# A change to a kernel

A Trainium2 kernel in raw Bass. Each change is traced through the code before it is run; then its result is given, and at the end why.

## The inputs

From the reference program:

~~~python
kernel_name = 'mk_conv_seq_d2_conv_nchw384_r4_236d52'
~~~

The reference program's inputs, by name, type and shape:

~~~text
x: float32 [32, 96, 16, 16]
L0_conv_qkv_w: float32 [96, 288]
L0_conv_qkv_b: float32 [288]
L0_conv_proj_w: float32 [96, 96]
L0_conv_proj_b: float32 [96]
L0_conv_rel_bias: float32 [225, 12]
L0_conv_norm1_g: float32 [96]
L0_conv_norm1_b: float32 [96]
L0_conv_norm2_g: float32 [96]
L0_conv_norm2_b: float32 [96]
L0_conv_fc1_w: float32 [96, 384]
L0_conv_fc1_b: float32 [384]
L0_conv_fc2_w: float32 [384, 96]
L0_conv_fc2_b: float32 [96]
L1_conv_ln_g: float32 [96, 16, 16]
L1_conv_ln_b: float32 [96, 16, 16]
L1_conv_wq_p: float32 [8, 12, 12]
L1_conv_bq_p: float32 [8, 12]
L1_conv_wq_d: float32 [96, 1, 3, 3]
L1_conv_bq_d: float32 [96]
L1_conv_wk_p: float32 [8, 12, 12]
L1_conv_bk_p: float32 [8, 12]
L1_conv_wk_d: float32 [96, 1, 3, 3]
L1_conv_bk_d: float32 [96]
L1_conv_wv_p: float32 [8, 12, 12]
L1_conv_bv_p: float32 [8, 12]
L1_conv_wv_d: float32 [96, 1, 3, 3]
L1_conv_bv_d: float32 [96]
L1_conv_alpha: float32 [8]
L1_conv_w_f: float32 [96, 96]
L1_conv_b_f: float32 [96]
~~~

## The kernel

This version passes the check below. Parts that the changes do not touch are left out, as marked.

~~~python
from contextlib import ExitStack
import numpy as np
import concourse.bass as bass
from concourse import mybir
ALU = mybir.AluOpType
ACT = mybir.ActivationFunctionType
AX_X = mybir.AxisListType.X
F32 = mybir.dt.float32
B, C, H, W = 32, 96, 16, 16
N = H * W
HEADS, HD = 12, 8
WS, SS = 8, 4
WN = WS * WS
GROUP = 4
NG = HEADS // GROUP
PAIRS = 2
HP = HEADS // 2
SC = HEADS * WN
VC = HD + 1
HID = 4 * C
HT = HID // 128
REL = 2 * WS - 1
NH2, HC = 8, 12
HALF_C = C // 2
TILE_HEADS = 4
ROUNDS = NH2 // TILE_HEADS
EPS = 1e-5
SCALE = HD ** -0.5
PADW = W + 2
SIDE = 3
TAPS = SIDE * SIDE
STACK = SIDE * HC + SIDE + 1
PATCH = (H - 1) * PADW + W
CHUNK = 2 * N
# ... lines 35 to 38 left out
def need(engine, semaphore, count):
    if isinstance(count, int) and count <= 0:
        return
    engine.wait_ge(semaphore, count)
def led_image_loop(engine, step):
# ... lines 44 to 47 left out
    image_loop(engine, step, tail=2)
    step(B, B // 2, 0)
def image_loop(engine, step, tail=1, lead=1, between=None, start=0):
    for half in range(lead):
        for par in range(2):
            if half * 2 + par >= start:
                step(half * 2 + par, half, par)
        if between:
            between(half)
    with engine.Fori(lead, B // 2 - tail) as i:
        step(i * 2, i, 0)
        step(i * 2 + 1, i, 1)
    for half in range(B // 2 - tail, B // 2):
        step(half * 2, half, 0)
        step(half * 2 + 1, half, 1)
def real(t):
    return not isinstance(t, int) or 0 <= t < B
def up_to(t):
    return min(t + 1, B) if isinstance(t, int) else t + 1
def past(t):
    return isinstance(t, int) and t >= B
def fill(nc, free, square, count):
    for _ in range(count):
        nc.tensor.matmul(free, square, square, start=True, stop=True, skip_group_check=True)
def is_image(t, other):
    return isinstance(t, int) and t == other
def build(nc, a):
    ctx = ExitStack()
    with ctx:
        def sb(name, shape, dt=F32):
            return ctx.enter_context(nc.sbuf_tensor(name, shape, dt))
        def sem(name):
            return ctx.enter_context(nc.semaphore(name))
        stream = sb("stream", [C, B * N])
        ident = sb("ident", [128, 128])
# ... lines 83 to 89 stand in the diff
            ("final", [C, 128]), ("final_b", [C, 1]), ("alpha", [C, 1]))}
        weights_in = sem("weights_in")
        zeroed_final = sem("zeroed_final")
        with ExitStack() as p1:
            window_attention(nc, p1, a, sem, stream, ident, center, average, w, weights_in, zeroed_final)
# ... lines 95 to 101 stand in the diff
    return ap.rearrange("p (r c) -> p r c", c=width)
def shifted(ap, p):
    rows = grid(ap)
    if p == 0:
        return rows[:, :, SS:SS + WS]
    wrapped = rows[:, :, WS + SS:W]
    return bass.AP(wrapped.tensor, wrapped.offset, [*wrapped.ap[:-1], [-(WS + SS), 2], [1, SS]])
def window_rows(ap, p):
    return ap.rearrange("p (r c) -> p r c", c=WS) if p == 0 else ap.rearrange("p (r b c) -> p r b c", b=2, c=SS)
def weight_loads(a, w):
    def column(name, k=0, n=C):
        return a[name][k * n:(k + 1) * n].rearrange("(c a) -> c a", a=1)
# ... lines 114 to 120 stand in the diff
        (w["ln_b"][:, :], a["L1_conv_ln_b"].rearrange("c h w -> c (h w)")),
        *((w["final"][:, 64 * r:64 * r + HALF_C], a["L1_conv_w_f"][:, r * HALF_C:(r + 1) * HALF_C]) for r in range(2)),
        (w["final_b"][:, :], column("L1_conv_b_f")),
    ]
    loads += [(w["fc1_b"][:, k:k + 1], column("L0_conv_fc1_b", k, 128)) for k in range(HT)]
    for k, n in enumerate("qkv"):
        loads += [
            (w["point"][:, k, :], a[f"L1_conv_w{n}_p"].rearrange("h o c -> (h o) c")),
            (w["point_b"][:, k:k + 1], a[f"L1_conv_b{n}_p"].rearrange("h (c a) -> (h c) a", a=1)),
            (w["taps"][:, k, :], a[f"L1_conv_w{n}_d"].rearrange("c a i j -> c (a i j)")),
            (w["taps_b"][:, k:k + 1], a[f"L1_conv_b{n}_d"].rearrange("(c a) -> c a", a=1)),
        ]
    loads += [(w["alpha"][h * HC:(h + 1) * HC, :],
               a["L1_conv_alpha"][h:h + 1].rearrange("(b a) -> b a", a=1).to_broadcast((HC, 1))) for h in range(NH2)]
    return loads
def window_attention(nc, ctx, a, sem, stream, ident, center, average, w_late, weights_in, zeroed_final):
    def sb(name, shape, dt=F32):
        return ctx.enter_context(nc.sbuf_tensor(name, shape, dt))
    def bank(name, count=1):
        return ctx.enter_context(nc.psum_tensor(name, [128, count, 512], F32))
    head_mask = sb("head_mask", [C, GROUP])
    shift_mask = sb("shift_mask", [128, PAIRS, WN])
    rel_rows = sb("rel_rows", [128, WN, HEADS])
    bias = sb("bias", [128, PAIRS, SC])
# ... lines 145 to 154 left out
    token_stats = sb("token_stats", [128, 2, 6])
    spread = sb("spread", [128, 2, 2])
    log_var = sb("log_var", [128, 2])
    eps = sb("eps", [128, 1])
    rstd = sb("rstd", [128, 2])
    scaled = sb("scaled", [128, 2, C])
    x_now = sb("x_now", [C, 2, N])
    normed = sb("normed", [C, N])
    q_sb = sb("q_sb", [C, N])
    k_blocks = sb("k_blocks", [C, GROUP, N])
# ... lines 165 to 189 left out
    set_up = sem("set_up")
    bias_set = sem("bias_set")
    pe_set = sem("pe_set")
    folded = sem("folded")
# ... lines 194 to 205 left out
    block = ctx.enter_context(nc.Block())
    @block.sync
    def _(sp):
        def column(name):
            return a[name].rearrange("(c a) -> c a", a=1)
        first = ((center[:, :], a["c_center"]), (w_in[:, :], a["L0_conv_qkv_w"]),
# ... lines 212 to 220 left out
        def load(t, par):
            need(sp, s["tokens_ready"], t - 1)
            image = x[bass.ds(t, 1)].rearrange("a c h w -> c (a h w)")
            sp.dma_start(x_now[:, par, 0:N - SS * W], image[:, SS * W:N]).then_inc(x_now_in[par], 16)
            sp.dma_start(x_now[:, par, N - SS * W:N], image[:, 0:SS * W]).then_inc(x_now_in[par], 16)
        def load_stream(t):
# ... lines 227 to 229 left out
            at = t * N
            sp.dma_start(stream[:, at:at + N - SS * W], image[:, SS * W:N]).then_inc(stream_in[par], 16)
            sp.dma_start(stream[:, at + N - SS * W:at + N], image[:, 0:SS * W]).then_inc(stream_in[par], 16)
        load(0, 0)
        sp.dma_start(ident[:, :], a["c_ident"]).then_inc(turning_in, 16)
        for dst, src in first:
            sp.dma_start(dst, src).then_inc(consts_in, 16)
        load(1, 1)
        for dst, src in second:
            sp.dma_start(dst, src).then_inc(second_in, 16)
# ... lines 240 to 243 left out
        sp.wait_ge(zeroed_final, 1)
        for t in range(4, B):
            load(t, t % 2)
            load_stream(t - 2)
            for dst, src in late[2 * (t - 4):2 * (t - 3)]:
                sp.dma_start(dst, src).then_inc(weights_in, 16)
        load_stream(B - 2)
        load_stream(B - 1)
        sp.wait_ge(weights_in, 16 * len(late))
    @block.gpsimd
    def _(pool):
        nc.gpsimd.memset(eps[:, :], EPS).then_inc(zeroed, 1)
        table = a["L0_conv_rel_bias"]
        for upper in range(2):
            for y in range(WS):
                runs = bass.AP(table.tensor, y * REL * HEADS, [[HEADS, WS], [REL * HEADS, WS], [1, WS * HEADS]])
                at = upper * WN + y * WS
# ... lines 261 to 271 left out
        for p in range(PAIRS):
            nc.gpsimd.tensor_tensor(bias[:, p, :].rearrange("p (h m) -> p h m", m=WN),
                                    rel_rows[:, ::-1, :].rearrange("p m h -> p h m"),
                                    shift_mask[:, p, :].unsqueeze(1).to_broadcast((128, HEADS, WN)),
                                    ALU.add).then_inc(bias_set, 1)
# ... lines 277 to 282 left out
        def step(t, half, par):
            subtract_peak(t, 0, par)
            subtract_peak(t, 1, par)
        image_loop(pool, step)
    @block.scalar
    def _(act):
        def inverse_deviation(t):
            act.wait_ge(s["spread_ready"], (t + 1) * 2)
            need(act, s["rstd_ready"], t)
            nc.scalar.activation(log_var[:, :], spread[:, :, 1], ACT.Ln, bias=eps[:, 0:1]).then_inc(s["log_ready"], 1)
            act.wait_ge(s["log_ready"], t + 1)
            need(act, s["scaled_ready"], t * 2)
            nc.scalar.activation(rstd[:, :], log_var[:, :], ACT.Exp, scale=-0.5).then_inc(s["rstd_ready"], 1)
        def scale(t):
            act.wait_ge(s["rstd_ready"], t + 1)
            need(act, s["turned_back"], t)
            for h in range(2):
                nc.scalar.activation(scaled[:, h, :], ps_tokens[:, h, :], ACT.Copy,
                                     scale=rstd[:, h:h + 1]).then_inc(s["scaled_ready"], 1)
        def copy_normed(t):
            act.wait_ge(s["turned_back"], t + 1)
            need(act, s["v_ready"], t)
            for p in range(PAIRS):
                nc.scalar.copy(window_rows(normed[:, p * 2 * WN:(p + 1) * 2 * WN], p),
                               shifted(ps_scaled, p)).then_inc(s["normed_ready"], 1)
# ... lines 308 to 313 left out
        def copy_v(t, par):
# ... lines 315 to 318 left out
            for e in range(2):
                half = slice(64 * e, 64 * e + 64)
# ... lines 321 to 336 left out
        def step(t, half, par):
            if real(t):
                copy_ot(t, 0, par)
            if real(t + 1):
                exponent(t + 1, 0, 1 - par)
            if real(t + 2):
                copy_q(t + 2)
            if real(t + 3):
                inverse_deviation(t + 3)
                scale(t + 3)
            if real(t + 1):
                copy_turned(t + 1, 0)
            if real(t):
                copy_ot(t, 1, par)
            if real(t + 1):
                exponent(t + 1, 1, 1 - par)
            if real(t + 3):
                copy_normed(t + 3)
            if real(t + 2):
                copy_v(t + 2, par)
            if real(t + 1):
                copy_turned(t + 1, 1)
        led_image_loop(act, step)
    @block.vector
    def _(dve):
# ... lines 362 to 365 left out
        def measure(t):
            dve.wait_ge(s["tokens_ready"], t + 1)
            need(dve, s["spread_ready"], t * 2)
            for h in range(2):
                nc.vector.bn_stats(token_stats[:, h, :], ps_tokens[:, h, :]).then_inc(s["stats_ready"], 1)
# ... lines 371 to 409 left out
        def add_residual(t, half, par):
            dve.wait_ge(stream_in[1 - par], half * 32 if par == 0 else (half + 1) * 32)
            dve.wait_ge(s["proj_ready"], t + 1)
            dst = stream[:, bass.ds(t * N, N)]
            nc.vector.scalar_tensor_tensor(out=dst, in0=ps_proj, scalar=b_proj[:, 0:1], in1=dst,
                                           op0=ALU.add, op1=ALU.add).then_inc(s["residual_done"], 1)
        def prepare():
# ... lines 417 to 420 left out
            nc.vector.tensor_tensor(b_k[:, :], ps_out[0:C, 0, 1:2], cols[:, 3:4], ALU.add).then_inc(set_up, 1)
            nc.vector.tensor_tensor(b_v[:, :], ps_out[0:C, 0, 2:3], cols[:, 4:5], ALU.add).then_inc(set_up, 1)
            dve.wait_ge(set_up, 3)
            nc.vector.tensor_scalar(b_q[:, :], b_q[:, :], SCALE, None, ALU.mult).then_inc(set_up, 1)
            dve.wait_ge(folded, 1)
            nc.vector.tensor_copy(w_qkv[:, :], ps_folded).then_inc(centred, 1)
        def step(t, half, par):
            if real(t + 3):
                gather_spread()
            if is_image(t, -3):
                prepare()
            if real(t + 2):
                copy_k(t + 2)
            if real(t):
                weigh_heads(t, 1)
            if real(t - 1):
                add_residual(t - 1, half, par)
            if real(t + 2):
                add_bias(t + 2, 0, par)
                find_peak(t + 2, 0, par)
            if real(t + 1):
                weigh_heads(t + 1, 0)
            if real(t + 2):
                add_bias(t + 2, 1, par)
            if real(t + 4):
                measure(t + 4)
                await_stats(t + 4)
            if real(t + 2):
                find_peak(t + 2, 1, par)
# ... lines 450 to 452 left out
    def _(pe):
        def fold_q_k_v():
            pe.wait_ge(consts_in, 16 * FIRST)
            for k in range(3):
                nc.tensor.matmul(ps_out[0:C, 0, k:k + 1], w_in[:, k * C:(k + 1) * C], cols[:, 1:2],
                                 start=True, stop=True, skip_group_check=True).then_inc(pe_set, 1)
        def fold_v():
            pe.wait_ge(second_in, 16 * SECOND)
            pe.wait_ge(set_up, 4)
            nc.tensor.matmul(ps_out[0:C, 0, 0:1], w_proj[:, :], b_v[:, 0:1], start=True, stop=True).then_inc(pe_set, 1)
        def fold_mean():
            pe.wait_ge(set_up, 1)
            nc.tensor.matmul(ps_folded, center[:, :], w_gained[:, :], start=True, stop=True).then_inc(folded, 1)
        def turn_tokens(t, half, par):
            pe.wait_ge(x_now_in[par], (half + 1) * 32)
            need(pe, s["scaled_ready"], t * 2)
            need(pe, s["normed_ready"], t * PAIRS)
            for h in range(2):
                mm = nc.tensor.transpose(ps_tokens[:, h, :], x_now[:, par, h * 128:(h + 1) * 128], ident[0:C, 0:C])
            mm.then_inc(s["tokens_ready"], 1)
        def turn_back(t):
            pe.wait_ge(s["scaled_ready"], (t + 1) * 2)
            for h in range(2):
                mm = nc.tensor.transpose(ps_scaled[:, h * 128:(h + 1) * 128], scaled[:, h, :], ident[:, :])
            mm.then_inc(s["turned_back"], 1)
        def make_q_and_k(t):
            if is_image(t, 0):
                pe.wait_ge(centred, 1)
            pe.wait_ge(s["normed_ready"], (t + 1) * PAIRS)
            need(pe, s["biased"], t * 2)
            nc.tensor.matmul(ps_q, w_qkv[:, 0:C], normed[:, :], start=True, stop=True,
                             skip_group_check=True).then_inc(s["q_ready"], 1)
            nc.tensor.matmul(ps_k, w_qkv[:, C:2 * C], normed[:, :], start=True, stop=True,
                             skip_group_check=True).then_inc(s["k_ready"], 1)
        def make_v(t):
            need(pe, s["residual_done"], t - 2)
            heads = w_qkv[:, 2 * C:3 * C].rearrange("c (q e d) -> c q e d", e=2, d=HD)
            for window in range(2 * PAIRS):
                for e in range(2):
                    mm = nc.tensor.matmul(ps_v[64 * e:64 * e + 64, window, :, :], normed[:, window * WN:(window + 1) * WN],
                                          heads[:, :, e, :], start=True, stop=True, skip_group_check=True)
            mm.then_inc(s["v_ready"], 1)
        def score(t, p):
# ... lines 496 to 499 left out
            for g in range(NG):
                ch = slice(32 * g, 32 * g + 32)
                for w in range(2):
                    tokens = slice((2 * p + w) * WN, (2 * p + w + 1) * WN)
                    q, k = q_sb[ch, tokens], k_blocks[ch, :, tokens]
                    mm = nc.tensor.matmul(ps_scores[64 * w:64 * w + 64, g, 0:GROUP * WN], q, k, start=True, stop=True,
                                          skip_group_check=True)
            mm.then_inc(s["scores_ready"], 1)
        def turn(t, p, par):
# ... lines 509 to 511 left out
            for q in range(HP):
                mm = nc.tensor.transpose(ps_turned[:, q * 128:(q + 1) * 128],
                                         scores[:, par, p, q * 128:(q + 1) * 128], ident[:, :])
            mm.then_inc(s["turned"], 1)
        def weigh(t, p, par):
            u = t * 2 + p
            if is_image(u, 0):
                pe.wait_ge(set_up, 6)
# ... lines 520 to 522 left out
            for q in range(HP):
                for top in range(2):
                    mm = nc.tensor.matmul(ps_out[64 * top:64 * top + 64, 0, q * 2 * VC:(q + 3) * 2 * VC],
# ... lines 526 to 528 left out
            mm.then_inc(s["pv_ready"], 1)
        def turn_heads(t, p):
            u = t * 2 + p
            pe.wait_ge(s["heads_ready"], u + 1)
            nc.tensor.transpose(ps_ot, heads_out[:, :], ident[:, :]).then_inc(s["ot_ready"], 1)
# ... lines 534 to 539 left out
        def step(t, half, par):
            last = is_image(t, B - 1)
            free = ps_a[0:C, 0, 0:C] if last else ps_probs[0:C, 0, 0:C]
# ... lines 543 to 548 left out
            if last:
                fill(nc, free, blank[:, :], 3)
            if real(t):
                weigh(t, 1, par)
            if last:
                fill(nc, free, blank[:, :], 4)
            if real(t + 1):
                turn(t + 1, 0, 1 - par)
            if is_image(t, -2):
                fill(nc, free, blank[:, :], 10)
            if real(t + 2):
                score(t + 2, 0)
            if is_image(t, -2):
# ... lines 562 to 564 left out
            if last:
                fill(nc, free, blank[:, :], 3)
            if is_image(t, -3):
                fill(nc, free, blank[:, :], 8)
            if real(t + 3):
                turn_back(t + 3)
            if real(t + 2):
                make_v(t + 2)
            if real(t + 1):
                weigh(t + 1, 0, 1 - par)
            if is_image(t, -2):
                fill(nc, free, blank[:, :], 4)
            if real(t + 2):
                score(t + 2, 1)
            if real(t + 4):
                turn_tokens(t + 4, half + 2, par)
            if is_image(t, -3):
                fold_q_k_v()
                fold_mean()
                fill(nc, free, blank[:, :], 6)
            if is_image(t, -2):
                fill(nc, free, blank[:, :], 6)
            if real(t + 1):
                turn(t + 1, 1, 1 - par)
        pe.wait_ge(blanked, 1)
# ... lines 590 to 728 stand in the diff
    for t in range(SLOTS):
        step(t, 0, t)
    with engine.Fori(1, B // SLOTS - 2) as i:
        for slot in range(SLOTS):
            step(i * SLOTS + slot, i, slot)
    for t in range(B - 2 * SLOTS, B):
        step(t, t // SLOTS, t % SLOTS)
def channel_attention(nc, ctx, sem, stream, mixed, stats, ident, average, w, stack_ones, out):
    def sb(name, shape, dt=F32):
        return ctx.enter_context(nc.sbuf_tensor(name, shape, dt))
    def bank(name, count=1):
        return ctx.enter_context(nc.psum_tensor(name, [128, count, 512], F32))
    moments = sb("moments", [C, B, 2])
    mean2 = sb("mean2", [C, B, 2])
    mean = sb("mean", [C, B])
    spread2 = sb("spread2", [C, B, 2])
    log_var = sb("log_var3", [C, B])
    eps = sb("eps3", [C, 1])
    products = sb("products", [C, 3, SIDE, 128])
    conv_w = sb("conv_w", [128, 2, SIDE, TILE_HEADS, 32])
    final_w = sb("final_w", [128, C])
# ... lines 750 to 752 left out
    x_gained = sb("x_gained", [C, N])
    x_pad = sb("x_pad", [C, SLOTS, PADW, PADW])
    x_stack = sb("x_stack", [128, SLOTS, TILE_HEADS, ROWS])
    qk_sb = sb("qk_sb", [128, ROUNDS, N])
    v_sb = sb("v_sb", [128, 2, ROUNDS, N])
    tokens = sb("tokens", [128, 2, ROUNDS, 128])
# ... lines 759 to 763 left out
    av_sb = sb("av_sb", [128, N])
    y_sb = sb("y_sb", [C, 2, N])
    padded_x = nc.dram_tensor("padded_x", (B, C, PADW * PADW), F32, kind="Internal").ap()
    ps_qk_banks = bank("ps_qk", ROUNDS)
    ps_v_banks = bank("ps_v3", ROUNDS)
    ps_qk, ps_v = ps_qk_banks[:, :, 0:N], ps_v_banks[:, :, 0:N]
# ... lines 770 to 772 left out
    ps_av = bank("ps_av")[:, 0, 0:N]
    ps_y_bank = bank("ps_y3")
    ps_y = ps_y_bank[0:C, 0, 0:N]
# ... lines 776 to 801 left out
    def pads_zeroed(engine):
        engine.wait_ge(zeroed, ZEROED)
    def gather(engine, t, lap, slot, half, landed):
        need(engine, s["v_ready"], t - SLOTS + 1)
        engine.wait_ge(written[slot], (lap + 1) * 16)
        image = padded_x[bass.ds(t, 1)]
        for i in range(SIDE):
            rows = bass.AP(image.tensor, image.offset + half * TILE_HEADS * HC * PADW * PADW + i * PADW,
                           [[PADW * PADW, HC], [HC * PADW * PADW, TILE_HEADS], [1, ROWS]])
            engine.dma_start(x_stack[64 * half + i * HC:64 * half + (i + 1) * HC, slot, :, :], rows).then_inc(landed[slot], 16)
    block = ctx.enter_context(nc.Block())
    @block.sync
    def _(sp):
        for half in range(ROUNDS):
            sp.dma_start(x_stack[64 * half + SIDE * HC:64 * half + STACK, :, :, :].rearrange("p b h m -> p (b h) m"),
                         stack_ones[:, 0, 0:1, :].to_broadcast((SIDE + 1, SLOTS * TILE_HEADS, ROWS))).then_inc(ones_in, 16)
        pads_zeroed(sp)
        def write(t, slot):
            sp.wait_ge(s["x_padded"], t + 1)
            sp.dma_start(padded_x[bass.ds(t, 1)].rearrange("a p m -> (a p) m"), x_pad[:, slot, :, :].rearrange("p r c -> p (r c)")).then_inc(written[slot], 16)
        def store(t, par):
            sp.wait_ge(s["y_ready"], t + 1)
            sp.dma_start(out[bass.ds(t, 1)].rearrange("a c h w -> c (a h w)"), y_sb[:, par, :]).then_inc(out_done[par], 16)
# ... lines 825 to 828 left out
        def step(t, lap, slot):
            if not past(t + SLOTS):
                gather(sp, t + SLOTS, lap + 1, slot, 0, stacked_sp)
            if not is_image(t, 0):
                store(t - 1, 1 - slot % 2)
            if not past(t + AHEAD):
                write(t + AHEAD, (slot + AHEAD) % SLOTS)
        lap_loop(sp, step)
        store(B - 1, 1)
        for par in range(2):
            sp.wait_ge(out_done[par], 16 * (B // 2))
    @block.gpsimd
    def _(pool):
        nc.gpsimd.memset(products[:, :, :, :], 0.0).then_inc(products_zeroed, 1)
        nc.gpsimd.memset(conv_w[:, :, :, :, :], 0.0).then_inc(zeroed, 1)
        nc.gpsimd.memset(eps[:, :], EPS).then_inc(zeroed, 1)
        nc.gpsimd.memset(x_pad[:, :, :, :], 0.0).then_inc(zeroed, 1)
        nc.gpsimd.memset(attn[:, :, :], 0.0).then_inc(zeroed, 1)
        nc.gpsimd.memset(own_head[:, :], 0.0).then_inc(zeroed, 1)
        pool.wait_ge(zeroed, 5)
        for k in range(TILE_HEADS):
            nc.gpsimd.memset(own_head[32 * k:32 * k + 32, k:k + 1], 1.0).then_inc(zeroed, 1)
        for t in range(SLOTS):
            gather(pool, t, 0, t, 1, stacked_pool)
        def step(t, lap, slot):
            if not past(t + SLOTS):
                gather(pool, t + SLOTS, lap + 1, slot, 1, stacked_pool)
        lap_loop(pool, step)
    @block.scalar
    def _(act):
# ... lines 859 to 861 left out
        nc.scalar.activation(log_var[:, :], spread2[:, :, 0], ACT.Ln, scale=0.5, bias=eps[:, 0:1]).then_inc(log_set, 1)
        act.wait_ge(log_set, 1)
        nc.scalar.activation(moments[:, :, 0], log_var[:, :], ACT.Exp, scale=-0.5).then_inc(rstd_set, 1)
        act.wait_ge(moments_set, 8)
        act.wait_ge(rstd_set, 1)
        def take_moment(t, par):
            need(act, s["normed"], t - 1)
            nc.scalar.copy(moment[:, par, :], moments[:, bass.ds(t, 1), :].rearrange("p a b -> p (a b)")).then_inc(s["moment_ready"], 1)
        def pad_x(t, lap, slot):
            act.wait_ge(s["normed"], t + 1)
            need(act, written[slot], lap * 16)
            nc.scalar.copy(x_pad[:, slot, 1:H + 1, 1:W + 1], grid(mixed[:, bass.ds(t * N, N)])).then_inc(s["x_padded"], 1)
        def copy_qk(t):
            act.wait_ge(s["qk_ready"], t + 1)
            need(act, s["tok_ready"], t)
            nc.scalar.copy(qk_sb[:, :, :], ps_qk).then_inc(s["qk_copied"], 1)
        def copy_v(t, par):
            act.wait_ge(s["v_ready"], t + 1)
            need(act, s["av_ready"], t - 1)
            nc.scalar.copy(v_sb[:, par, :, :], ps_v).then_inc(s["v_copied"], 1)
        def exponent(t):
            act.wait_ge(s["shifted"], t + 1)
            nc.scalar.activation(logits[:, :, :], logits[:, :, :], ACT.Exp).then_inc(s["exp_ready"], 1)
        def copy_av(t):
            act.wait_ge(s["av_ready"], t + 1)
            need(act, s["final_ready"], t)
            nc.scalar.copy(av_sb[:, :], ps_av).then_inc(s["av_copied"], 1)
# ... lines 889 to 892 left out
        for place, kind in enumerate((1, 0, 2)):
            act.wait_ge(weights_turned, SIDE * (kind + 1))
            for half in range(ROUNDS):
                rows, heads = slice(64 * half, 64 * half + STACK), slice(half * HALF_C, (half + 1) * HALF_C)
# ... lines 897 to 907 left out
        def step(t, lap, slot):
            if not is_image(t, 0):
                copy_av(t - 1)
            if not past(t + 1):
                copy_qk(t + 1)
            exponent(t)
            if not past(t + AHEAD + 1):
                take_moment(t + AHEAD + 1, (slot + AHEAD + 1) % 2)
            if not past(t + 1):
                copy_v(t + 1, 1 - slot % 2)
            if not past(t + AHEAD):
                pad_x(t + AHEAD, lap + (slot + AHEAD) // SLOTS, (slot + AHEAD) % SLOTS)
# ... lines 920 to 922 left out
    def _(dve):
# ... lines 924 to 951 left out
        def copy_tokens(t):
            dve.wait_ge(s["tok_ready"], t + 1)
            need(dve, s["gram_ready"], t)
            nc.vector.tensor_copy(tokens[:, :, :, :], ps_tok).then_inc(s["tok_copied"], 1)
# ... lines 956 to 988 left out
        for k in range(3):
            taps = w["taps"][:, k, :].rearrange("p (i j) -> p j i", i=SIDE)
            for half in range(ROUNDS):
                at = 64 * half
# ... lines 993 to 1005 left out
        def step(t, lap, slot):
            copy_tokens(t)
            if not past(t + AHEAD):
                take_gain(t + AHEAD, (slot + AHEAD) % 2)
            shift_logits(t)
            if not past(t + AHEAD):
                take_offset(t + AHEAD, (slot + AHEAD) % 2)
            normalise(t)
            if not is_image(t, 0):
                finish(t - 1, lap * 2 + (slot // 2 if slot % 2 else slot // 2 - 1), 1 - slot % 2)
# ... lines 1016 to 1018 left out
    def _(pe):
# ... lines 1020 to 1036 left out
        def convolve(t, slot, kind, ps, ready):
            for j in range(SIDE):
                for r in range(ROUNDS):
                    rows = slice(64 * r, 64 * r + STACK)
                    for k in range(TILE_HEADS):
                        mm = nc.tensor.matmul(ps[32 * k:32 * k + 32, r, :], conv_w[rows, kind, j, k, :],
# ... lines 1043 to 1049 left out
        def turn_tokens(t):
            pe.wait_ge(s["qk_copied"], t + 1)
            need(pe, s["tok_copied"], t)
            for n in range(2):
                for r in range(ROUNDS):
                    mm = nc.tensor.transpose(ps_tok[:, n, r, :], qk_sb[:, r, n * 128:(n + 1) * 128], ident[:, :])
            mm.then_inc(s["tok_ready"], 1)
        def gram(t):
            pe.wait_ge(s["tok_copied"], t + 1)
            need(pe, s["shifted"], t)
            for r in range(ROUNDS):
                for n in range(2):
                    for k in range(TILE_HEADS):
                        mm = nc.tensor.matmul(ps_gram[32 * k:32 * k + 32, r, :], tokens[:, n, r, 32 * k:32 * k + 32],
# ... lines 1064 to 1079 left out
        def step(t, lap, slot):
            turn_tokens(t)
            if not past(t + 1):
                await_taps(t + 1, lap + (slot + 1) // SLOTS, (slot + 1) % SLOTS)
            if not is_image(t, 0):
                attend(t - 1, 1 - slot % 2)
            if not past(t + 1):
                convolve(t + 1, (slot + 1) % SLOTS, 0, ps_qk, s["qk_ready"])
                pe.wait_ge(s["v_copied"], t + 1)
            gram(t)
            if not past(t + 1):
                convolve(t + 1, (slot + 1) % SLOTS, 1, ps_v, s["v_ready"])
            if not is_image(t, 0):
                finalise(t - 1)
# ... lines 1094 to 1139 left out
~~~

## The check

Each version is built for the chip and then run in the instruction-level simulator with its race detector on. The run must end, and the outputs must be finite and agree with the reference within bounds. A version can fail by a data race, a semaphore race, a deadlock, NaN or inf, wrong values, a read of memory that it has not written, or a refusal by the build. The simulator fills memory that was never written with NaN and refuses most reads of bytes that still belong to an earlier tile. The race detector takes semaphore waits and drains, with what follows from them, as order. Queue order serves between TensorE's matmuls and transposes, except in the row-tile case below; on another engine it does not order a compute instruction's write after an earlier compute instruction's read, whatever the distance. It also counts as data races, when nothing orders them, two engines on one PSUM bank and 32-partition quadrant, reads included; two matmuls from different row tiles of one tiling mode into one bank and quadrant; and two Pool instructions in which different Q7 cores both read or both write the same 16 partitions, the cores being counted from each operand's start partition. A wait on an engine's compute instruction covers its earlier compute instructions. Most reads of SBUF or PSUM bytes last written under another tensor's name are refused, padding included.

## Change 1, to the kernel above

~~~diff
--- before.py
+++ after.py
@@ -83,7 +83,7 @@
         center = sb("center", [C, C])
         average = sb("average", [C, C])
         w = {name: sb(name, shape) for name, shape in (
-            ("fc1", [C, HID]), ("fc2", [128, HT, C]), ("fc1_b", [128, HT]), ("fc2_b", [C, 1]),
+            ("fc1", [C, HID]), ("fc2", [128, HT, C]), ("fc1_b", [128, HT]), ("fc2_b", [128, C // 32]),
             ("norm2_g", [C, 1]), ("norm2_b", [C, 1]),
             ("ln_g", [C, N]), ("ln_b", [C, N]),
             ("point", [C, 3, HC]), ("point_b", [C, 3]), ("taps", [C, 3, TAPS]), ("taps_b", [C, 3]),
@@ -95,7 +95,7 @@
         mixed = sb("mixed", [C, B * N])
         stats = sb("stats", [C, B, 6])
         with ExitStack() as p2:
-            mlp(nc, p2, sem, stream, mixed, stats, center, average, w)
+            mlp(nc, p2, sem, stream, mixed, stats, ident, center, average, w)
         with ExitStack() as p3:
             channel_attention(nc, p3, sem, stream, mixed, stats, ident, average, w, a["c_stack_ones"], a["out"])
 def grid(ap, width=W):
@@ -114,7 +114,7 @@
     loads = [
         (w["fc1"][:, :], a["L0_conv_fc1_w"]),
         (w["fc2"][:, :, :], a["L0_conv_fc2_w"].rearrange("(k p) c -> p k c", p=128)),
-        (w["fc2_b"][:, :], column("L0_conv_fc2_b")),
+        *((w["fc2_b"][32 * r:32 * r + 32, k:k + 1], column("L0_conv_fc2_b", k, 32)) for r in range(4) for k in range(C // 32)),
         (w["norm2_g"][:, :], column("L0_conv_norm2_g")),
         (w["norm2_b"][:, :], column("L0_conv_norm2_b")),
         (w["ln_g"][:, :], a["L1_conv_ln_g"].rearrange("c h w -> c (h w)")),
@@ -590,139 +590,293 @@
         fill(nc, ps_probs[0:C, 0, 0:C], blank[:, :], 10)
         pe.wait_ge(turning_in, 16)
         led_image_loop(pe, step)
-def chunk_loop(engine, n, step):
-    step(0, 0, 0)
-    step(1, 0, 1)
-    with engine.Fori(1, n // 2 - 1) as i:
-        step(i * 2, i, 0)
-        step(i * 2 + 1, i, 1)
-    step(n - 2, n // 2 - 1, 0)
-    step(n - 1, n // 2 - 1, 1)
-def mlp(nc, ctx, sem, stream, mixed, stats, center, average, w):
-    CHUNKS = B * N // CHUNK
-    HALVES = 2
+def mlp(nc, ctx, sem, stream, mixed, stats, ident, center, average, w):
+    ROWS4 = 4
+    SLICES = C // 32
+    GROUPS = B * N // (CHUNK * ROWS4)
+    BLOCKS = CHUNK // 128
+    IMAGES = ROWS4 * CHUNK // N
+    PARTS = 16 * ROWS4 * SLICES
     def sb(name, shape, dt=F32):
         return ctx.enter_context(nc.sbuf_tensor(name, shape, dt))
-    fc1 = sb("fc1_scaled", [C, HID])
+    fc1_gained = sb("fc1_gained", [C, HID])
+    fc1 = sb("fc1_sliced", [128, SLICES, HID])
     fc1_b = sb("fc1_b_folded", [128, HT])
-    squares = sb("squares2", [C, 2, CHUNK])
-    log_var = sb("log_var2", [C, 2, CHUNK])
-    rstd = sb("rstd2", [C, 2, CHUNK])
-    eps = sb("eps2", [C, 1])
-    hidden = sb("hidden", [128, 2, HT, CHUNK])
-    ps_hidden = ctx.enter_context(nc.psum_tensor("ps_hidden", [128, 2 * HT, CHUNK], F32))
+    token_stats = sb("token_stats2", [128, 2, BLOCKS, 6])
+    spread = sb("spread_mlp", [128, ROWS4, BLOCKS, 2])
+    eps = sb("eps2", [128, 1])
+    log_var = sb("log_var2", [128, ROWS4, BLOCKS])
+    rstd = sb("rstd2", [128, ROWS4, BLOCKS])
+    tokens = sb("tokens2", [128, ROWS4, BLOCKS, C])
+    scaled = sb("scaled2", [128, BLOCKS, SLICES, ROWS4, 32])
+    normed = sb("normed2", [128, SLICES, CHUNK])
+    x_sliced = sb("x_sliced", [128, 2, SLICES, CHUNK])
+    y_sliced = sb("y_sliced", [128, 2, SLICES, CHUNK])
+    hidden = sb("hidden", [128, 2, ROWS4, HT, CHUNK])
+    ps_hidden = ctx.enter_context(nc.psum_tensor("ps_hidden", [128, ROWS4, CHUNK], F32))
     ps_y = ctx.enter_context(nc.psum_tensor("ps_y", [128, 2, CHUNK], F32))
-    ps_centred = ps_y[0:C, :, :]
-    ps_var = ps_hidden[:, 2 * HT - 2:2 * HT, :]
+    ps_turn = ctx.enter_context(nc.psum_tensor("ps_turn", [128, 2, CHUNK], F32))
+    ps_fold = (ps_y[:, 0, 0:HID], ps_y[:, 1, 0:HID], ps_turn[:, 0, 0:HID])
+    ps_fold_b = ps_turn[:, 1, 0:HT]
     eps_set = sem("eps_set")
-    set_up = sem("set_up_mlp")
-    pe_set = sem("pe_set_mlp")
+    gained = sem("gained_mlp")
+    folded = sem("folded_mlp")
+    fold_copied = sem("fold_copied_mlp")
+    bias_set = sem("bias_set_mlp")
+    x_in = [sem("x_in0"), sem("x_in1")]
+    y_out = [sem("y_out0"), sem("y_out1")]
     s = {n: sem(n + "_2") for n in (
-        "centred_ready", "squares_ready", "centred_copied", "var_ready", "log_ready", "rstd_ready", "normed_ready",
-        "hidden_ready", "gelu_ready", "y_ready", "mixed_ready", "stats_ready")}
+        "tokens_ready", "stats_ready", "spread_ready", "tokens_copied", "log_ready", "rstd_ready", "scaled_ready", "turned_ready", "normed_ready",
+        "hidden_ready", "gelu_ready", "y_ready", "mixed_ready", "moments_ready")}
+    def tokens_home(k):
+        return (ps_hidden[:, k, :] if k < ROWS4 else ps_turn[:, k % 2, :])[:, 0:BLOCKS * C].rearrange("p (b c) -> p b c", c=C)
     block = ctx.enter_context(nc.Block())
+    @block.sync
+    def _(sp):
+        def slice_x(g):
+            need(sp, s["mixed_ready"], (g - 1) * SLICES * 2)
+            for c in range(SLICES):
+                for r in range(ROWS4):
+                    at = (g * ROWS4 + r) * CHUNK
+                    sp.dma_start(x_sliced[32 * r:32 * r + 32, g % 2, c, :],
+                                 stream[32 * c:32 * c + 32, at:at + CHUNK]).then_inc(x_in[g % 2], 16)
+        def join_y(g, c):
+            sp.wait_ge(s["mixed_ready"], (g * SLICES + c + 1) * 2)
+            for r in range(ROWS4):
+                at = (g * ROWS4 + r) * CHUNK
+                sp.dma_start(mixed[32 * c:32 * c + 32, at:at + CHUNK],
+                             y_sliced[32 * r:32 * r + 32, g % 2, c, :]).then_inc(y_out[g % 2], 16)
+        slice_x(0)
+        slice_x(1)
+        for g in range(GROUPS):
+            for c in range(SLICES):
+                join_y(g, c)
+            if g + 2 < GROUPS:
+                sp.wait_ge(x_in[g % 2], (g // 2 + 1) * PARTS)
+                slice_x(g + 2)
+    @block.tensor
+    def _(pe):
+        def turn_tokens(k):
+            g, r = k // ROWS4, k % ROWS4
+            if g > 0 and r < 2:
+                pe.wait_ge(s["normed_ready"], g * SLICES)
+            if g > 0 and r > 1:
+                pe.wait_ge(s["tokens_copied"], (g - 1) * ROWS4 + r - 1)
+            home = tokens_home(k)
+            for b in range(BLOCKS):
+                at = k * CHUNK + b * 128
+                mm = nc.tensor.transpose(home[:, b, :], stream[:, at:at + 128], ident[0:C, 0:C])
+            mm.then_inc(s["tokens_ready"], 1)
+        def turn_back(g, c):
+            pe.wait_ge(s["scaled_ready"], (g + 1) * ROWS4)
+            if g == 0:
+                pe.wait_ge(fold_copied, SLICES)
+                pe.wait_ge(bias_set, 1)
+            if c == 2:
+                pe.wait_ge(s["normed_ready"], g * SLICES + 1)
+            for b in range(BLOCKS):
+                mm = nc.tensor.transpose(ps_turn[:, c % 2, b * 128:(b + 1) * 128],
+                                         scaled[:, b, c, :, :].rearrange("p r c -> p (r c)"), ident[:, :])
+            mm.then_inc(s["turned_ready"], 1)
+        def up(g, m):
+            need(pe, s["gelu_ready"], (g * HT + m) * ROWS4)
+            for c in range(SLICES):
+                if m == 0:
+                    pe.wait_ge(s["normed_ready"], g * SLICES + c + 1)
+                for r in range(ROWS4):
+                    rows = slice(32 * r, 32 * r + 32)
+                    mm = nc.tensor.matmul(ps_hidden[:, r, :], fc1[rows, c, m * 128:(m + 1) * 128], normed[rows, c, :],
+                                          start=(c == 0), stop=(c == SLICES - 1))
+            mm.then_inc(s["hidden_ready"], 1)
+        def down(g, c):
+            n = g * SLICES + c
+            pe.wait_ge(s["gelu_ready"], (g + 1) * HT * ROWS4)
+            need(pe, s["mixed_ready"], (n - 1) * 2)
+            for h in range(HT):
+                for r in range(ROWS4):
+                    mm = nc.tensor.matmul(ps_y[32 * r:32 * r + 32, n % 2, :], w["fc2"][:, h, 32 * c:32 * c + 32],
+                                          hidden[:, g % 2, r, h, :], start=(h == 0), stop=(h == HT - 1))
+            mm.then_inc(s["y_ready"], 1)
+        for k in range(ROWS4):
+            turn_tokens(k)
+        for h in range(HT):
+            mm = nc.tensor.matmul(ps_fold_b[:, h:h + 1], w["fc1"][:, h * 128:(h + 1) * 128], w["norm2_b"][:, :],
+                                  start=True, stop=True, skip_group_check=True)
+        mm.then_inc(folded, 1)
+        pe.wait_ge(gained, 1)
+        for c in range(SLICES):
+            for r in range(ROWS4):
+                mm = nc.tensor.matmul(ps_fold[c][32 * r:32 * r + 32, :], center[:, 32 * c:32 * c + 32], fc1_gained[:, :],
+                                      start=True, stop=True, skip_group_check=True)
+            mm.then_inc(folded, 1)
+        pe.wait_ge(bias_set, 1)
+        fill(nc, ps_turn[0:C, 1, 0:C], average[:, :], 16)
+        for c in range(SLICES):
+            turn_back(0, c)
+        for g in range(GROUPS):
+            more = g + 1 < GROUPS
+            up(g, 0)
+            if more:
+                turn_tokens((g + 1) * ROWS4)
+            if g > 0:
+                down(g - 1, 0)
+            if more:
+                turn_tokens((g + 1) * ROWS4 + 1)
+            up(g, 1)
+            if more:
+                turn_tokens((g + 1) * ROWS4 + 2)
+                turn_tokens((g + 1) * ROWS4 + 3)
+            if g > 0:
+                down(g - 1, 1)
+            up(g, 2)
+            if g > 0:
+                down(g - 1, 2)
+            if more:
+                for c in range(SLICES):
+                    turn_back(g + 1, c)
+        for c in range(SLICES):
+            down(GROUPS - 1, c)
+        fill(nc, ps_hidden[0:C, 0, 0:C], average[:, :], 10)
     @block.gpsimd
     def _(pool):
         nc.gpsimd.memset(eps[:, :], EPS).then_inc(eps_set, 1)
-    @block.tensor
-    def _(pe):
-        def centre(k, par):
-            need(pe, s["centred_copied"], k - 1)
-            nc.tensor.matmul(ps_centred[:, par, :], center[:, :], stream[:, bass.ds(k * CHUNK, CHUNK)],
-                             start=True, stop=True).then_inc(s["centred_ready"], 1)
-        def spread(k, par):
-            pe.wait_ge(s["squares_ready"], k + 1)
-            need(pe, s["log_ready"], k - 1)
-            nc.tensor.matmul(ps_var[0:C, par, :], average[:, :], squares[:, par, :],
-                             start=True, stop=True).then_inc(s["var_ready"], 1)
-        def normalise_step(k, half, par):
-            if not is_image(k, CHUNKS - 1):
-                centre(k + 1, 1 - par)
-            spread(k, par)
-        centre(0, 0)
-        for h in range(HT):
-            nc.tensor.matmul(ps_var[:, 1, h:h + 1], w["fc1"][:, h * 128:(h + 1) * 128], w["norm2_b"][:, :],
-                             start=True, stop=True, skip_group_check=True).then_inc(pe_set, 1)
-        fill(nc, ps_hidden[0:C, 0, 0:C], average[:, :], 10)
-        pe.wait_ge(set_up, 2)
-        chunk_loop(pe, CHUNKS, normalise_step)
-        def up(k, par):
-            need(pe, s["gelu_ready"], (k - 1) * HT)
-            for h in range(HT):
-                nc.tensor.matmul(ps_hidden[:, par * HT + h, :], fc1[:, h * 128:(h + 1) * 128],
-                                 mixed[:, bass.ds(k * CHUNK, CHUNK)], start=True, stop=True).then_inc(s["hidden_ready"], 1)
-        def down(k, par):
-            need(pe, s["mixed_ready"], (k - 1) * HALVES)
-            for h in range(HT):
-                pe.wait_ge(s["gelu_ready"], k * HT + h + 1)
-                mm = nc.tensor.matmul(ps_y[0:C, par, :], w["fc2"][:, h, :], hidden[:, par, h, :],
-                                      start=(h == 0), stop=(h == HT - 1))
-            mm.then_inc(s["y_ready"], 1)
-        def step(k, half, par):
-            if not is_image(k, CHUNKS - 1):
-                up(k + 1, 1 - par)
-            down(k, par)
-        pe.wait_ge(s["normed_ready"], 1)
-        up(0, 0)
-        pe.wait_ge(s["normed_ready"], CHUNKS)
-        chunk_loop(pe, CHUNKS, step)
-        fill(nc, ps_hidden[0:C, 0, 0:C], average[:, :], 10)
+        def scale(g, r):
+            pool.wait_ge(s["rstd_ready"], ROWS4 + g)
+            pool.wait_ge(s["tokens_copied"], (g - 1) * ROWS4 + r + 1)
+            pool.wait_ge(s["turned_ready"], g * SLICES)
+            nc.gpsimd.tensor_tensor(scaled[:, :, :, r, :], tokens[:, r, :, :].rearrange("p b (s c) -> p b s c", c=32),
+                                    rstd[:, r, :].unsqueeze(2).unsqueeze(2).to_broadcast((128, BLOCKS, SLICES, 32)),
+                                    ALU.mult).then_inc(s["scaled_ready"], 1)
+        for g in range(1, GROUPS):
+            for r in range(ROWS4):
+                scale(g, r)
     @block.scalar
     def _(act):
-        def square(k, par):
-            act.wait_ge(s["centred_ready"], k + 1)
-            need(act, s["var_ready"], k - 1)
-            nc.scalar.activation(squares[:, par, :], ps_centred[:, par, :], ACT.Square).then_inc(s["squares_ready"], 1)
-        def normalise_step(k, half, par):
-            if not is_image(k, CHUNKS - 1):
-                square(k + 1, 1 - par)
-            act.wait_ge(s["var_ready"], k + 1)
-            need(act, s["rstd_ready"], k - 1)
-            nc.scalar.activation(log_var[:, par, :], ps_var[0:C, par, :], ACT.Ln, bias=eps[:, 0:1]).then_inc(s["log_ready"], 1)
-            act.wait_ge(s["log_ready"], k + 1)
-            need(act, s["normed_ready"], k - 1)
-            nc.scalar.activation(rstd[:, par, :], log_var[:, par, :], ACT.Exp, scale=-0.5).then_inc(s["rstd_ready"], 1)
+        def first_scale(r):
+            act.wait_ge(s["spread_ready"], (r + 1) * BLOCKS)
+            nc.scalar.activation(log_var[:, r, :], spread[:, r, :, 1], ACT.Ln, bias=eps[:, 0:1]).then_inc(s["log_ready"], 1)
+            act.wait_ge(s["log_ready"], r + 1)
+            nc.scalar.activation(rstd[:, r, :], log_var[:, r, :], ACT.Exp, scale=-0.5).then_inc(s["rstd_ready"], 1)
+            act.wait_ge(s["rstd_ready"], r + 1)
+            home = tokens_home(r)
+            for b in range(BLOCKS):
+                mm = nc.scalar.activation(scaled[:, b, :, r, :], home[:, b, :].rearrange("p (s c) -> p s c", c=32), ACT.Copy,
+                                          scale=rstd[:, r, b:b + 1])
+            mm.then_inc(s["scaled_ready"], 1)
+        def copy_tokens(k):
+            act.wait_ge(s["stats_ready"], (k + 1) * BLOCKS)
+            need(act, s["scaled_ready"], k // ROWS4 * ROWS4)
+            nc.scalar.copy(tokens[:, k % ROWS4, :, :], tokens_home(k)).then_inc(s["tokens_copied"], 1)
+        def inverse_deviation(g):
+            nc.scalar.preload_act_table_set("natural_log_exp_and_others")
+            act.wait_ge(s["spread_ready"], (g + 1) * ROWS4 * BLOCKS)
+            act.wait_ge(s["rstd_ready"], ROWS4 + g - 1)
+            nc.scalar.activation(log_var[:, :, :], spread[:, :, :, 1], ACT.Ln, bias=eps[:, 0:1]).then_inc(s["log_ready"], 1)
+            act.wait_ge(s["log_ready"], ROWS4 + g)
+            act.wait_ge(s["scaled_ready"], g * ROWS4)
+            nc.scalar.activation(rstd[:, :, :], log_var[:, :, :], ACT.Exp, scale=-0.5).then_inc(s["rstd_ready"], 1)
+            nc.scalar.preload_act_table_set("gelu_and_others")
+        def gelu(g, m):
+            act.wait_ge(s["hidden_ready"], g * HT + m + 1)
+            need(act, s["y_ready"], (g - 1) * SLICES)
+            for r in range(ROWS4):
+                nc.scalar.activation(hidden[:, g % 2, r, m, :], ps_hidden[:, r, :], ACT.Gelu,
+                                     bias=fc1_b[:, m:m + 1]).then_inc(s["gelu_ready"], 1)
         nc.scalar.preload_act_table_set("natural_log_exp_and_others")
+        for c in range(SLICES):
+            act.wait_ge(folded, c + 2)
+            nc.scalar.copy(fc1[:, c, :], ps_fold[c]).then_inc(fold_copied, 1)
         act.wait_ge(eps_set, 1)
-        square(0, 0)
-        chunk_loop(act, CHUNKS, normalise_step)
-        def step(k, half, par):
-            need(act, s["y_ready"], k - 1)
-            for h in range(HT):
-                act.wait_ge(s["hidden_ready"], k * HT + h + 1)
-                nc.scalar.activation(hidden[:, par, h, :], ps_hidden[:, par * HT + h, :], ACT.Gelu,
-                                     bias=fc1_b[:, h:h + 1]).then_inc(s["gelu_ready"], 1)
+        for r in range(ROWS4):
+            first_scale(r)
         nc.scalar.preload_act_table_set("gelu_and_others")
-        chunk_loop(act, CHUNKS, step)
+        act.wait_ge(bias_set, 1)
+        for g in range(GROUPS):
+            more = g + 1 < GROUPS
+            gelu(g, 0)
+            if more:
+                copy_tokens((g + 1) * ROWS4)
+                copy_tokens((g + 1) * ROWS4 + 1)
+            gelu(g, 1)
+            if more:
+                copy_tokens((g + 1) * ROWS4 + 2)
+                copy_tokens((g + 1) * ROWS4 + 3)
+                inverse_deviation(g + 1)
+            gelu(g, 2)
     @block.vector
     def _(dve):
-        nc.vector.tensor_scalar(fc1[:, :], w["fc1"][:, :], w["norm2_g"][:, 0:1], None, ALU.mult).then_inc(set_up, 1)
-        dve.wait_ge(pe_set, HT)
-        nc.vector.tensor_tensor(fc1_b[:, :], ps_var[:, 1, 0:HT], w["fc1_b"][:, :], ALU.add).then_inc(set_up, 1)
-        def copy_centred(k, par):
-            dve.wait_ge(s["squares_ready"], k + 1)
-            nc.vector.tensor_copy(mixed[:, bass.ds(k * CHUNK, CHUNK)], ps_centred[:, par, :]).then_inc(s["centred_copied"], 1)
-        def normalise_step(k, half, par):
-            if not is_image(k, CHUNKS - 1):
-                copy_centred(k + 1, 1 - par)
-            dve.wait_ge(s["rstd_ready"], k + 1)
-            dve.wait_ge(s["centred_copied"], k + 1)
-            chunk = mixed[:, bass.ds(k * CHUNK, CHUNK)]
-            nc.vector.tensor_tensor(chunk, chunk, rstd[:, par, :], ALU.mult).then_inc(s["normed_ready"], 1)
-        copy_centred(0, 0)
-        chunk_loop(dve, CHUNKS, normalise_step)
-        def step(k, half, par):
-            dve.wait_ge(s["y_ready"], k + 1)
-            def images(ap):
-                return ap.rearrange("p (j n) -> p j n", n=N)
-            y, x, to = images(ps_y[0:C, par, :]), images(stream[:, bass.ds(k * CHUNK, CHUNK)]), images(mixed[:, bass.ds(k * CHUNK, CHUNK)])
+        def measure(k):
+            home = tokens_home(k)
+            dve.wait_ge(s["tokens_ready"], k + 1)
+            need(dve, s["spread_ready"], k * BLOCKS)
+            for b in range(BLOCKS):
+                nc.vector.bn_stats(token_stats[:, k % 2, b, :], home[:, b, :]).then_inc(s["stats_ready"], 1)
+            dve.wait_ge(s["stats_ready"], (k + 1) * BLOCKS)
+            if k // ROWS4 == 1:
+                dve.wait_ge(s["log_ready"], ROWS4)
+            if k // ROWS4 > 1:
+                dve.wait_ge(s["log_ready"], ROWS4 + k // ROWS4 - 1)
+            for b in range(BLOCKS):
+                nc.vector.bn_aggr(spread[:, k % ROWS4, b, :], token_stats[:, k % 2, b, :]).then_inc(s["spread_ready"], 1)
+        def copy_normed(g, c):
+            dve.wait_ge(s["turned_ready"], g * SLICES + c + 1)
+            need(dve, s["hidden_ready"], g * HT)
+            nc.vector.tensor_copy(normed[:, c, :], ps_turn[:, c % 2, :]).then_inc(s["normed_ready"], 1)
+        def images(ap):
+            return ap.rearrange("p (j n) -> p j n", n=N)
+        def add_residual(g, c):
+            n, par = g * SLICES + c, g % 2
+            dve.wait_ge(s["y_ready"], n + 1)
+            dve.wait_ge(x_in[par], (g // 2 + 1) * PARTS)
+            need(dve, y_out[par], g // 2 * PARTS)
+            y, x, to = images(ps_y[:, n % 2, :]), images(x_sliced[:, par, c, :]), images(y_sliced[:, par, c, :])
             for here, there in ((slice(0, N - SS * W), slice(SS * W, N)), (slice(N - SS * W, N), slice(0, SS * W))):
-                nc.vector.scalar_tensor_tensor(out=to[:, :, there], in0=y[:, :, here], scalar=w["fc2_b"][:, 0:1],
+                nc.vector.scalar_tensor_tensor(out=to[:, :, there], in0=y[:, :, here], scalar=w["fc2_b"][:, c:c + 1],
                                                in1=x[:, :, here], op0=ALU.add, op1=ALU.add).then_inc(s["mixed_ready"], 1)
-            dve.wait_ge(s["mixed_ready"], (k + 1) * HALVES)
-            for j in range(2):
-                nc.vector.bn_stats(stats[:, bass.ds(k * 2 + j, 1), :], mixed[:, bass.ds(k * CHUNK + j * N, N)]).then_inc(s["stats_ready"], 1)
-        chunk_loop(dve, CHUNKS, step)
+        def take_moments(g, first, last):
+            dve.wait_ge(y_out[g % 2], (g // 2 + 1) * PARTS)
+            for j in range(g * IMAGES + first, g * IMAGES + last):
+                nc.vector.bn_stats(stats[:, j, :], mixed[:, j * N:(j + 1) * N]).then_inc(s["moments_ready"], 1)
+        nc.vector.tensor_scalar(fc1_gained[:, :], w["fc1"][:, :], w["norm2_g"][:, 0:1], None, ALU.mult).then_inc(gained, 1)
+        for k in range(ROWS4):
+            measure(k)
+            if k == 0:
+                dve.wait_ge(folded, 1)
+                nc.vector.tensor_tensor(fc1_b[:, :], ps_fold_b, w["fc1_b"][:, :], ALU.add).then_inc(bias_set, 1)
+        for c in range(SLICES):
+            copy_normed(0, c)
+        for g in range(GROUPS):
+            more = g + 1 < GROUPS
+            if more:
+                measure((g + 1) * ROWS4)
+            if g > 1:
+                take_moments(g - 2, 0, 3)
+            if more:
+                measure((g + 1) * ROWS4 + 1)
+            if g > 0:
+                add_residual(g - 1, 0)
+            if g > 1:
+                take_moments(g - 2, 3, 4)
+            if more:
+                measure((g + 1) * ROWS4 + 2)
+            if g > 1:
+                take_moments(g - 2, 4, 7)
+            if more:
+                measure((g + 1) * ROWS4 + 3)
+            if g > 0:
+                add_residual(g - 1, 1)
+            if g > 1:
+                take_moments(g - 2, 7, 8)
+            if more:
+                for c in range(SLICES):
+                    copy_normed(g + 1, c)
+            if g > 0:
+                add_residual(g - 1, 2)
+        add_residual(GROUPS - 1, 0)
+        take_moments(GROUPS - 2, 0, 8)
+        add_residual(GROUPS - 1, 1)
+        add_residual(GROUPS - 1, 2)
+        take_moments(GROUPS - 1, 0, 8)
 SLOTS = 4
 AHEAD = 6
 def lap_loop(engine, step):
~~~

### Trace

1. The diff, hunk by hunk.
 - `fc2_b` goes from [96,1] to [128,3].
 - `mlp` receives `ident`.
 - The one `fc2_b` load becomes 12 loads of 32 rows each.
 - `chunk_loop` goes. `mlp` is rewritten as 4 groups of 4 chunks, with new SBUF tiles, PSUM `ps_hidden` (4 banks), `ps_y` (2) and `ps_turn` (2), 23 semaphores in place of 15, DMA work on SP and scaling on Pool.

2. Constants. HID=384, HT=3, SLICES=3, GROUPS=8192/2048=4, BLOCKS=4, IMAGES=8, PARTS=192. PSUM is 4+2+2=8 banks, exactly all of it. SBUF: the largest new tile, `hidden`, is 2·4·3·2048=49,152 bytes. All `mlp` tiles come to about 99 KB. With `stream` and `mixed` at 32 KiB each plus the weights, the total is near 172 KB, well under 208 KiB.

3. Does the late-load loop still issue every load? The slices `late[2*(t-4):2*(t-3)]` for t=4..31 cover 56 entries. If `late` is the list from `weight_loads` (its line is left out), it had 10+3+12+8=33 entries and now has 44. `sp.wait_ge(weights_in, 16 * len(late))` is reachable.

4. Weight folding. `ps_fold[c]` lies in `ps_y` bank 0, `ps_y` bank 1 and `ps_turn` bank 0; `ps_fold_b` is in `ps_turn` bank 1. The bias matmuls raise `folded` to 1 and the folds to 2, 3, 4; ACT waits c+2. DVE reads bank 1 after `folded`≥1 while PE writes other banks. PE's fill into bank 1 follows `pe.wait_ge(bias_set, 1)`. `turn_back(0, c)` waits `fold_copied`≥3, which frees `ps_turn` bank 0 and both `ps_y` banks. The algebra: fc1 becomes centerᵀ·(g·fc1), so an uncentred x·rstd gives the same product as before. It is replicated in all four quadrants, as `fc1[rows, c, ...]` needs.

5. First tokens. `turn_tokens(0..3)` write `ps_hidden` banks 0..3. DVE runs `bn_stats` on bank r, and ACT's `first_scale(r)` waits `spread_ready`≥4(r+1), which follows those reads. DVE may then be in bank r+1, so no bank is shared. `up(0,0)` overwrites these banks only after PE has waited `scaled_ready`≥4 (all ACT reads) and `normed_ready`≥1 (DVE's earlier reads).

6. Row tiles. In `up`, K=32 at rows 32r gives four row tiles. Do two reach one bank? The output is `ps_hidden[:, r, :]`, so row tile r owns bank r, and the c accumulation stays on that tile. The Trainium skill's PSUM page flags different row tiles in one bank; that does not occur here. In `down`, K=128 with M=32 writes quadrant r of one bank, and `start` clears only bank × quadrant, as that same page measures. The four open groups do not clear one another.

7. The `ps_turn` rotation, group 1. `turn_tokens(4)` and `(5)` wait `normed_ready`≥3, so all copies of group 0 are finished. `turn_tokens(6)` waits `tokens_copied`≥1 and `(7)` waits ≥2: ACT copied chunks 4 and 5, each after their `stats_ready`. `turn_back(1,0)` waits `scaled_ready`≥8. Pool's `scale(1,3)` waited `tokens_copied`≥4, so both banks are free. `turn_back(g,2)` reuses bank 0 after `normed_ready`≥3g+1. Counts shift by 4 or 3 per group, so the order also holds for groups 2 and 3.

8. SBUF reuse.
 - `tokens`: `copy_tokens(8)` waits `scaled_ready`≥8.
 - `scaled`: Pool waits `turned_ready`≥3g.
 - `rstd`: ACT waits `scaled_ready`≥4g before Exp.
 - `log_var`: waits `rstd_ready`≥3+g.
 - `spread`: DVE waits `log_ready`≥4 for group 1, 5 for group 2, 6 for group 3, which are the Ln counts of the preceding group.
 - `normed`: waits `hidden_ready`≥3g.
 - `hidden`: gelu of group 2 waits `y_ready`≥3.
 Same-engine reads after writes in `measure` and `first_scale` each have a wait.

9. Pool's operand. `rstd[:, r, :].unsqueeze(2).unsqueeze(2)` is (128,4,1,1), broadcast to (128,4,3,32). The output has three free dims with steps 384, 128 and 1, within the three 3-D patterns the Trainium skill gives for tensor_tensor. All operands are in SBUF and start at partition 0, so no two Q7 cores cross.

10. Layout. `scaled[:, b, c, :, :]` flattened is r·32+j, so `turn_back` puts channel 32c+j of chunk r on partition 32r+j. `x_sliced` is loaded from `stream[32 * c:..., at:...]` to rows 32r, and `down` emits the same place. `fc2_b[32r+j, c]` is loaded from entry 32c+j. The halves swap uses the same `here`/`there` as before, and `join_y` returns the rows to `mixed` unpermuted. `take_moments(g)` covers images 8g..8g+7, exactly group g's four chunks.

11. DMA semaphores. `x_in[0]` gets 192 from group 0. SP waits 192 before `slice_x(2)` and also `mixed_ready`≥6, all residuals of group 0 having read `x_sliced`. DVE then waits 384. Can group 2's increments of `y_out[0]` meet group 0's wait? Group 2's joins follow `add_residual(2, 0)`, which waits `y_out[0]`≥192 first, so no. `add_residual(2,1)` waits 192 again when it is already reached. `take_moments(2)` and `(3)` wait 384 on each parity, which also covers the final stores.

12. Deadlock, middle trip g=1.
 - PE: up(1,0), turn 8, down(0,0), turn 9, up(1,1), turn 10, turn 11, down(0,1), up(1,2), down(0,2), turn_back(2).
 - ACT: gelu(1,0), copies 8 and 9, gelu(1,1), copies 10 and 11, inverse_deviation(2), gelu(1,2).
 - DVE: measure 8, 9, residual(0,0), measure 10, 11, residual(0,1), copy_normed(2), residual(0,2).
 Turn 10 needs copy 8, which needs measure 8 and gelu(1,0); all are earlier. down(0,2) needs `mixed_ready`≥2 from residual(0,0), which needs only down(0,0). inverse_deviation(2) needs measure 11 and `scaled_ready`≥8. Pool scales group 2 afterwards, releasing turn_back(2) and copy_normed(2). No cycle appears.

13. Last trip and tail. For g=3, `more` is false. down(3,1) is n=10 and needs `mixed_ready`≥18, which residual(2,2) supplies. down(3,2) needs 20, supplied by residual(3,0), earlier on DVE. `take_moments(2)` needs `join_y(2,*)`, which SP reaches after `slice_x(3)` with `mixed_ready`≥12. The closing fill into `ps_hidden` bank 0 follows `gelu_ready`≥48.

14. Remaining question: `up` and `down` leave out `skip_group_check` while several groups are open. They lie in separate banks, or in separate quadrants of one bank, so no zero region holds two groups. The Trainium skill does not say what the builder itself checks.

15. Weighing. No fault was found. The riskiest new access is the reuse of `ps_turn` by `turn_tokens` and `turn_back`, closed by `pe.wait_ge(s["tokens_copied"], (g - 1) * ROWS4 + r - 1)` with the `normed_ready` and `scaled_ready` waits. The remaining risk is the group check or name clashes in lines left out. The forecast is a pass.

Verdict before the run: it passes the check (chance of passing: 83 in 100).

### Result

The version passed the check. It also gave the right result on a Trainium2 chip.

## Why change 1 passed

A near version failed with a data race:

~~~text
PsumBankConflict: PSUM bank conflict (core 0): DVE READ(ps_turn) and the earlier Activation READ(ps_turn) both use PSUM bank 6, partitions 0-31, and nothing orders them: the earlier instruction is Activation instruction #512 and engine DVE is only synchronized with Activation instructions through #507.
Prior Instruction I-2720 : ACT TensorCopy wait:S[scaled_ready_2]>=4 out=[dt.float32@tokens2_set:[[1536, 128], [1, 384]]] in=[dt.float32@ps_turn_set:[[1024, 128], [1, 384]]]  update:S[tokens_copied_2]++1
[cut]
~~~

From that version to this one:

~~~diff
--- before.py
+++ after.py
@@ -663,5 +663,4 @@
             if g > 0 and r > 1:
                 pe.wait_ge(s["tokens_copied"], (g - 1) * ROWS4 + r - 1)
-                pe.wait_ge(s["spread_ready"], (k - 1) * BLOCKS)
             home = tokens_home(k)
             for b in range(BLOCKS):
@@ -766,5 +765,5 @@
             mm.then_inc(s["scaled_ready"], 1)
         def copy_tokens(k):
-            act.wait_ge(s["tokens_ready"], k + 1)
+            act.wait_ge(s["stats_ready"], (k + 1) * BLOCKS)
             need(act, s["scaled_ready"], k // ROWS4 * ROWS4)
             nc.scalar.copy(tokens[:, k % ROWS4, :, :], tokens_home(k)).then_inc(s["tokens_copied"], 1)
~~~

The tightest place is one `ps_turn` bank with two readers. `measure(k)` runs `bn_stats` on `tokens_home(k)` on DVE, and `copy_tokens(k)` copies the same bank on ACT; both depend on the same PE transposes.

This version makes the copy wait `act.wait_ge(s["stats_ready"], (k + 1) * BLOCKS)`. The four `bn_stats` of chunk k are then complete before ACT reads. The order carries on: `turn_tokens` with r > 1 waits `tokens_copied`, which now also stands for DVE's reads, and `turn_back` waits `scaled_ready`, which follows Pool's wait on `tokens_copied`.

In its place the near version had `act.wait_ge(s["tokens_ready"], k + 1)`. That releases ACT at the moment that releases DVE. Its message names an ACT TensorCopy that waits `scaled_ready_2` >= 4 and updates `tokens_copied_2`, in bank 6, so chunk 4 or 6. The DVE side is named only as a read of `ps_turn`; it is likely the `bn_stats` of the same chunk.

The deciding rule is in the message and in the Trainium skill's PSUM page: two engines may not access one bank and quadrant at once, reads against reads included. The page measured ScalarE-read with VectorE-read colliding on trn2. The near version on a chip is not run.

The trace in hindsight. The forecast was right. Step 7 decided it: chunks 4 and 5 are copied "each after their stats_ready", the wait that the near version lacked. It used that order to free the banks for PE and did not raise the clash of ACT and DVE reads there; step 5 did so only for `ps_hidden`. Step 12 says that residual(0,0) "needs only down(0,0)", while it also waits `x_in[0]` and follows `measure(9)` on DVE; both are supplied before down(0,2), so its conclusion stands. Step 3 rested on the left-out line that defines `late`. Step 9 took a pattern limit from a Vector engine page for a Pool instruction, and step 14 left the group check open. The pass settles that the check accepts both; the chip's right result is a separate observation.

To carry over. When a second engine begins to read a PSUM bank and quadrant that another engine also reads behind the same producer's semaphore, check that it waits on the first reader's completion and not merely on the producer's semaphore, since both readers pass that one together.
